# A change to a kernel

A Trainium2 kernel in raw Bass. Each change is traced through the code before it is run; then its result is given, and at the end why.

## The inputs

From the reference program:

~~~python
kernel_name = 'mk_macaron_d1_jaxref_r8_8792a2'
~~~

The reference program's inputs, by name, type and shape:

~~~text
L0_attn_hidden_states: float32 [8, 512, 128]
L0_attn_attention_mask: int32 [4, 512]
L0_attn_Wk: float32 [128, 128]
L0_attn_bk: float32 [128]
L0_attn_Wka: float32 [128, 128]
L0_attn_bka: float32 [128]
L0_attn_Wv: float32 [128, 128]
L0_attn_bv: float32 [128]
L0_attn_gamma: float32 [128]
L0_attn_beta: float32 [128]
L0_ffn_W_fc: float32 [512, 128]
L0_ffn_W_proj: float32 [128, 512]
~~~

## The kernel

This version passes the check below. Parts that the changes do not touch are left out, as marked.

~~~python
import math
from contextlib import ExitStack
import numpy as np
import concourse.bass as bass
from concourse import mybir
P = 128
F32 = mybir.dt.float32
F32R = mybir.dt.float32r
BF16 = mybir.dt.bfloat16
U8 = mybir.dt.uint8
ALU = mybir.AluOpType
ACT = mybir.ActivationFunctionType
AXIS = mybir.AxisListType
LN_EPS = 1e-5
SPIKE_DECAY, SPIKE_THRESHOLD, SPIKE_STEPS = 0.9, 1.0, 5
FF_JOBS = [("first", b) for b in range(7)] + \
          [("second", 0)] + \
          [("first", 7)] + \
          [("second", b) for b in range(1, 8)]
ATT_STEP = [3, 4, 5, 7, 8, 9, 10, 11]
CONTRACT_ORDER = (0, 1, 2, 3)
DVE_SQUARES = [(0,), ()]
NEXT_TO_LAST_DVE_SQUARES = (1,)
POOL_SQUARES = [(0,), (0,)]
SIGN_ADDS = [4, 0]
LAST_SQUARES = {"pool": (0,), "dve": (1, 2), "act": (3,)}
ATT_SETS = 3
class FeedForward:
    def __init__(self, i):
        self.layer, self.batch = FF_JOBS[i]
        self.index, self.lane, self.turn = i, i % 2, i // 2
# ... lines 32 to 40 left out
    def before(self, amount):
        return sum(amount(FeedForward(k)) for k in range(self.lane, self.index, 2))
def feed_forward(i):
    return [FeedForward(i)] if 0 <= i < len(FF_JOBS) else []
def attention(i):
    return [ATT_STEP.index(i)] if i in ATT_STEP else []
def spike_count(y):
    one = np.float32(SPIKE_THRESHOLD)
    mem, count = np.float32(0), 0
    for _ in range(SPIKE_STEPS):
        reset = np.float32(mem - one > 0)
        mem = np.float32(np.float32(np.float32(SPIKE_DECAY) * mem) + y) - reset * one
        count += int(mem - one > 0)
    return count
# ... lines 55 to 78 left out
    def after(value):
        return np.uint32(int(value.view(np.uint32)) + 1).view(np.float32)
    def stepped(scale, value, bias):
        return np.float32(float(scale) * float(value) + float(bias))
# ... lines 83 to 92 left out
def macaron_kernel(nc, x, wk, bk, wka, bka, wv, bv, gamma, beta, w_fc, w_proj, out):
    NB, S, D = x.shape
    NT = S // P
    FF = w_fc.shape[0]
    NC = FF // P
    HALF = S // 2
    assert D == P and S == 512 and FF == 512
    assert sorted(FF_JOBS) == sorted((l, b) for l in ("first", "second") for b in range(NB))
    for b in range(NB):
        assert FF_JOBS.index(("first", b)) + 3 <= ATT_STEP[b] <= FF_JOBS.index(("second", b)) - 3
    KEY_SCALE = float(1.0 / np.sqrt(np.float32(D)))
    SPIKE_LEVELS = spike_levels()
    LEVELS = [sign_form(level) for level in SPIKE_LEVELS]
    PAIRS = [pair_form(*SPIKE_LEVELS[0:2]), pair_form(*SPIKE_LEVELS[2:4])]
    NL = len(LEVELS)
    RESIDUAL_STEP = 0.5 / SPIKE_STEPS
    OFFSET = NL * RESIDUAL_STEP / 2
    WARM_UP, WARM_UP_TURN, WARM_UP_FIRST = 14, 8, 10
    STEPS = len(FF_JOBS) + 3
    FIRST_STEP = -3
    EPS_OF = {0: LN_EPS, 1: LN_EPS, "att": LN_EPS * LN_EPS / (1.0 + LN_EPS)}
    ATT_GAMMA_SCALE = 1.0 / math.sqrt(1.0 + LN_EPS)
    with ExitStack() as ctx:
        def sb(name, shape, dtype=F32):
            return ctx.enter_context(nc.sbuf_tensor(name, shape, dtype))
        def sem(name):
            return ctx.enter_context(nc.semaphore(name))
        def bank(name):
            return ctx.enter_context(nc.psum_tensor(name, [P, 512], F32))
        LANES = (0, 1)
        KINDS = (0, 1, "att")
        hidden = [bank(f"hidden{c}") for c in range(NC)]
        count_bank = hidden[NC - 1]
        work = [bank(f"work{l}") for l in LANES]
        att_work, att_value = bank("att_work"), bank("att_value")
        last_lane = (len(FF_JOBS) - 1) % 2
        y_tiles = [work[last_lane], att_work, att_value, hidden[0]]
        ident = sb("ident", [P, P])
        ident16 = sb("ident16", [P, P], BF16)
        ones = sb("ones", [P, S])
        minus_half = sb("minus_half", [P, NT])
        fc_raw = sb("fc_raw", [P, NC, P])
        proj_raw = sb("proj_raw", [P, NC, P])
        att_raw = sb("att_raw", [P, 3, P])
        vectors = sb("vectors", [P, 5])
        fc_hi = sb("fc_hi", [P, NC, P], F32R)
        fc_lo = sb("fc_lo", [P, NC, P], F32R)
        proj_t = sb("proj_t", [P, NC, P])
# ... lines 141 to 146 left out
        x_of = {k: [sb(f"x_{k}_{b}", [P, NT, P]) for b in range(NB)] for k in ("first", "att", "second", "out")}
        NEXT = {"first": "att", "second": "out"}
        stats = {k: sb(f"stats_{k}", [P, NT, 6]) for k in KINDS}
        moments = {k: sb(f"moments_{k}", [P, NT, 3]) for k in KINDS}
        neg_mean = {k: sb(f"neg_mean_{k}", [P, NT]) for k in KINDS}
        var_eps = {k: sb(f"var_eps_{k}", [P, NT]) for k in KINDS}
        rstd = {k: sb(f"rstd_{k}", [P, NT]) for k in KINDS}
        normed = {k: sb(f"normed_{k}", [P, NT, P]) for k in KINDS}
        in_hi = [sb(f"in_hi{l}", [P, S], F32R) for l in LANES]
        in_lo = [sb(f"in_lo{l}", [P, S], F32R) for l in LANES]
# ... lines 157 to 159 left out
        stairs = [sb(f"stairs{l}", [P, 3, S], U8) for l in LANES]
        sign_sum = [sb(f"sign_sum{l}", [P, S], BF16) for l in LANES]
# ... lines 162 to 170 left out
        attended = sb("attended", [P, S])
        zeros_made, ident_made, ident16_made = sem("zeros_made"), sem("ident_made"), sem("ident16_made")
        consts_made = sem("consts_made")
        x_loaded = [sem(f"x_loaded{b}") for b in range(NB)]
        fc_loaded, proj_loaded, att_loaded = sem("fc_loaded"), sem("proj_loaded"), sem("att_loaded")
        vectors_loaded = sem("vectors_loaded")
        fc_turned, proj_turned, att_turned = sem("fc_turned"), sem("proj_turned"), sem("att_turned")
        beta_mm = sem("beta_mm")
        fc_hi_made, fc_ready, proj_ready = sem("fc_hi_made"), sem("fc_ready"), sem("proj_ready")
# ... lines 180 to 183 left out
        def sems(name, kinds):
            return {k: sem(f"{name}_{k}") for k in kinds}
        stats_made, moments_made = sems("stats_made", KINDS), sems("moments_made", KINDS)
        ln_args_made, rstd_made = sems("ln_args_made", KINDS), sems("rstd_made", KINDS)
        normed_made = sems("normed_made", KINDS)
        turned, hi_made, lo_made = sems("turned", KINDS), sems("hi_made", KINDS), sems("lo_made", KINDS)
# ... lines 190 to 194 left out
        sign_sum_made = sems("sign_sum_made", LANES)
        x_made = sems("x_made", ("att", "second", "out"))
        y_tile_made, sign_tile_made = sem("y_tile_made"), sem("sign_tile_made")
        sum_tile_made, x_tile_made = sem("sum_tile_made"), sem("x_tile_made")
        key_mm, value_mm, key_made, att_mm = sem("key_mm"), sem("value_mm"), sem("key_made"), sem("att_mm")
        weight_made, sum_made, inv_made = sem("weight_made"), sem("sum_made"), sem("inv_made")
        share_made, share_key_made = sem("share_made"), sem("share_key_made")
        pooled_made, attended_made, attended_turned = sem("pooled_made"), sem("attended_made"), sem("attended_turned")
        def flat(tile):
            return tile[:].rearrange("p t d -> p (t d)")
        def wait_relu(engine, j, c):
            engine.wait_ge(relu_made[j.lane], NC * j.turn + c + 1)
        def wait_dve_square(engine, j, c):
            engine.wait_ge(squares_dve[j.lane], j.before(lambda k: len(k.dve_squares)) + j.dve_squares.index(c) + 1)
        x_tiles = x.rearrange("b (t p) d -> b p t d", p=P)
        out_tiles = out.rearrange("b (t p) d -> b p t d", p=P)
        block = ctx.enter_context(nc.Block())
        @block.sync
        def _(sp):
            sp.dma_start(x_of["first"][0][:], x_tiles[0]).then_inc(x_loaded[0], 16)
            sp.dma_start(proj_raw[:], w_proj.rearrange("d (c f) -> d c f", f=P)).then_inc(proj_loaded, 16)
            sp.dma_start(x_of["first"][1][:], x_tiles[1]).then_inc(x_loaded[1], 16)
            for k, w in enumerate((wk, wv, wka)):
                sp.dma_start(att_raw[:, k, :], w).then_inc(att_loaded, 16)
            sp.dma_start(x_of["first"][2][:], x_tiles[2]).then_inc(x_loaded[2], 16)
            for k, v in enumerate((bk, bv, bka, gamma, beta)):
                sp.dma_start(vectors[:, k:k + 1], v.rearrange("(p a) -> p a", a=1)).then_inc(vectors_loaded, 16)
            for b in range(3, NB):
                sp.dma_start(x_of["first"][b][:], x_tiles[b]).then_inc(x_loaded[b], 16)
            for b in range(NB - 1):
                sp.wait_ge(x_made["out"], b + 1)
                sp.dma_start(out_tiles[b], x_of["out"][b][:]).then_inc(out_stored, 16)
            for t in range(NT):
                sp.wait_ge(x_tile_made, t + 1)
                sp.dma_start(out_tiles[NB - 1][:, t, :], x_of["out"][NB - 1][:, t, :]).then_inc(out_stored, 16)
            sp.wait_ge(out_stored, 16 * (NB - 1 + NT))
        @block.gpsimd
        def _(pool):
            nc.gpsimd.memset(ident[:], 0.0).then_inc(zeros_made, 1)
            nc.gpsimd.memset(minus_half[:], -0.5).then_inc(zeros_made, 1)
            pool.wait_ge(zeros_made, 2)
            nc.gpsimd.affine_select(out=ident[:], in_=ident[:], compare_op=ALU.not_equal, fill=1.0,
                                    base=0, pattern=[[-1, P]], channel_multiplier=1).then_inc(ident_made, 1)
            def normalise(kind, turn, source, by_dve=False):
                pool.wait_ge(ln_args_made[kind], 2 * (turn + 1))
                nc.gpsimd.tensor_tensor(rstd[kind][:], var_eps[kind][:], minus_half[:],
                                        ALU.pow).then_inc(rstd_made[kind], 1)
                if by_dve:
                    return
                pool.wait_ge(rstd_made[kind], turn + 1)
                if turn:
                    pool.wait_ge(turned[kind], turn)
                for t in range(NT):
                    nc.gpsimd.tensor_scalar(normed[kind][:, t, :], source[:, t, :], neg_mean[kind][:, t:t + 1],
                                            rstd[kind][:, t:t + 1], ALU.add, ALU.mult).then_inc(normed_made[kind], 1)
            def ff_normalise(j):
                normalise(j.lane, j.turn, x_of[j.layer][j.batch], by_dve=j.index == 0)
            def att_normalise(b):
                normalise("att", b, x_of["att"][b])
            def ff_squares(j):
                for c in j.pool_squares:
                    wait_relu(pool, j, c)
                    nc.gpsimd.tensor_tensor(square[j.lane][:, c, :], relu[j.lane][:, c, :], relu[j.lane][:, c, :],
                                            ALU.mult).then_inc(squares_pool[j.lane], 1)
            def att_shares(b, half):
                cols = slice(half * HALF, (half + 1) * HALF)
                pool.wait_ge(inv_made, 2 * b + half + 1)
                if half == 0:
                    pool.wait_ge(key_made, b + 1)
                if b and half == 0:
                    pool.wait_ge(pooled_made, b)
                nc.gpsimd.tensor_tensor(share[:, cols], weight[b % ATT_SETS][:, cols], inv_sum[:, cols],
                                        ALU.mult).then_inc(share_made, 1)
                pool.wait_ge(share_made, 2 * b + half + 1)
                nc.gpsimd.tensor_tensor(share_key[:, cols], share[:, cols], key[b % ATT_SETS][:, cols],
                                        ALU.mult).then_inc(share_key_made, 1)
            for i in range(FIRST_STEP, STEPS):
                for b in attention(i - 1):
                    att_shares(b, 0)
                    att_shares(b, 1)
                for j in feed_forward(i + 2):
                    ff_normalise(j)
                for j in feed_forward(i + 1):
                    ff_squares(j)
                for b in attention(i + 2):
                    att_normalise(b)
        @block.scalar
        def _(act):
            act.dma_start(fc_raw[:], w_fc.rearrange("(c p) d -> p c d", p=P)).then_inc(fc_loaded, 16)
            def ff_hi(j):
                act.wait_ge(turned[j.lane], j.turn + 1)
                nc.scalar.activation(in_hi[j.lane][:], work[j.lane][:], ACT.Copy).then_inc(hi_made[j.lane], 1)
            def ff_relu(j, c):
                act.wait_ge(hidden_made[j.lane], NC * j.turn + c + 1)
                nc.scalar.activation(relu[j.lane][:, c, :], hidden[c][:], ACT.Relu).then_inc(relu_made[j.lane], 1)
            def ff_square(j, c):
                if c in j.act_squares:
                    wait_relu(act, j, c)
                    nc.scalar.activation(square[j.lane][:, c, :], relu[j.lane][:, c, :],
                                         ACT.Square).then_inc(squares_act[j.lane], 1)
# ... lines 295 to 302 left out
            def ff_sign(j, k):
                if j.is_last:
                    if k == 0:
                        last_signs()
                    return
                if k == 0:
                    act.wait_ge(y_made[j.lane], j.turn + 1)
                if k == 0 and j.turn:
                    act.wait_ge(count_made[j.lane], j.turn)
                if j.by_pairs:
                    if k < j.sign_parts:
                        func, (scale, bias) = ((ACT.Relu, PAIRS[0]), (ACT.Sign, LEVELS[4]), (ACT.Relu, PAIRS[1]))[k]
                        nc.scalar.activation(stairs[j.lane][:, k, :], work[j.lane][:], func, bias=bias,
                                             scale=scale).then_inc(signs_made[j.lane], 1)
                    return
                scale, bias = LEVELS[k]
                nc.scalar.activation(signs[j.lane][:, k, :], work[j.lane][:], ACT.Sign, bias=bias,
                                     scale=scale).then_inc(signs_made[j.lane], 1)
            def att_part_hi(b):
                act.wait_ge(turned["att"], b + 1)
                if b >= ATT_SETS:
                    act.wait_ge(value_mm, b - ATT_SETS + 1)
                nc.scalar.activation(att_hi[b % ATT_SETS][:], att_work[:], ACT.Copy).then_inc(hi_made["att"], 1)
# ... lines 326 to 333 left out
            def att_weight(b):
                act.wait_ge(att_mm, b + 1)
                if b == 0:
                    act.wait_ge(exp_bias_made, 1)
                nc.scalar.activation(weight[b % ATT_SETS][:], att_work[:], ACT.Exp, bias=exp_bias[:, 0:1],
                                     scale=KEY_SCALE).then_inc(weight_made, 1)
            act.wait_ge(fc_turned, 1)
            nc.scalar.activation(flat(fc_hi), hidden[2][:], ACT.Copy).then_inc(fc_hi_made, 1)
            act.wait_ge(proj_turned, 1)
            nc.scalar.activation(flat(proj_t), att_value[:], ACT.Copy).then_inc(proj_ready, 1)
            for i in range(FIRST_STEP, STEPS):
                for j in feed_forward(i - 1):
                    ff_sign(j, 0)
# ... lines 347 to 368 left out
                    ff_square(j, 3)
                for j in feed_forward(i + 1):
                    ff_hi(j)
                for b in attention(i + 1):
                    att_part_hi(b)
        @block.vector
        def _(dve):
            def layer_norm(kind, turn, source):
                for t in range(NT):
                    nc.vector.bn_stats(stats[kind][:, t, :], source[:, t, :]).then_inc(stats_made[kind], 1)
                for t in range(NT):
                    dve.wait_ge(stats_made[kind], NT * turn + t + 1)
                    nc.vector.bn_aggr(moments[kind][:, t, 0:2], stats[kind][:, t, :]).then_inc(moments_made[kind], 1)
                if turn:
                    dve.wait_ge(normed_made[kind], NT * turn)
                dve.wait_ge(moments_made[kind], NT * (turn + 1))
                if turn == 0:
                    dve.wait_ge(consts_made, 1 + len(KINDS))
                nc.vector.tensor_reduce(var_eps[kind][:], moments[kind][:, :, 1:3], AXIS.X,
                                        ALU.add).then_inc(ln_args_made[kind], 1)
                nc.vector.tensor_reduce(neg_mean[kind][:], moments[kind][:, :, 0:1], AXIS.X, ALU.add,
                                        negate=True).then_inc(ln_args_made[kind], 1)
            def ff_layer_norm(j):
                if j.layer == "first":
                    dve.wait_ge(x_loaded[j.batch], 16)
                else:
                    dve.wait_ge(x_made["second"], j.batch + 1)
                layer_norm(j.lane, j.turn, x_of[j.layer][j.batch])
            def att_layer_norm(b):
                dve.wait_ge(x_made["att"], b + 1)
                layer_norm("att", b, x_of["att"][b])
            def first_normalise(j):
                dve.wait_ge(rstd_made[j.lane], 1)
                for t in range(NT):
                    nc.vector.tensor_scalar(normed[j.lane][:, t, :], x_of[j.layer][j.batch][:, t, :],
                                            neg_mean[j.lane][:, t:t + 1], rstd[j.lane][:, t:t + 1], ALU.add,
                                            ALU.mult).then_inc(normed_made[j.lane], 1)
            def ff_lo(j):
                dve.wait_ge(hi_made[j.lane], j.turn + 1)
                nc.vector.tensor_tensor(in_lo[j.lane][:], work[j.lane][:], in_hi[j.lane][:].bitcast(F32),
                                        ALU.subtract).then_inc(lo_made[j.lane], 1)
            def att_part_lo(b):
                dve.wait_ge(hi_made["att"], b + 1)
                nc.vector.tensor_tensor(att_lo[b % ATT_SETS][:], att_work[:], att_hi[b % ATT_SETS][:].bitcast(F32),
                                        ALU.subtract).then_inc(lo_made["att"], 1)
            def ff_dve_square(j, c):
                if c in j.dve_squares:
                    wait_relu(dve, j, c)
                    nc.vector.tensor_tensor(square[j.lane][:, c, :], relu[j.lane][:, c, :], relu[j.lane][:, c, :],
                                            ALU.mult).then_inc(squares_dve[j.lane], 1)
            def last_tiles(j):
                for t in range(NT):
                    tokens = slice(t * P, (t + 1) * P)
                    dve.wait_ge(sign_tile_made, 3 * t + 2)
                    nc.vector.scalar_tensor_tensor(sign_sum[j.lane][:, tokens], stairs[j.lane][:, 0, tokens], 2.0,
                                                   stairs[j.lane][:, 1, tokens], ALU.min,
                                                   ALU.add).then_inc(sum_tile_made, 1)
                    dve.wait_ge(sign_tile_made, 3 * t + 3)
                    dve.wait_ge(sum_tile_made, 2 * t + 1)
                    nc.vector.scalar_tensor_tensor(sign_sum[j.lane][:, tokens], stairs[j.lane][:, 2, tokens], 2.0,
                                                   sign_sum[j.lane][:, tokens], ALU.min,
                                                   ALU.add).then_inc(sum_tile_made, 1)
                    dve.wait_ge(sum_tile_made, 2 * t + 2)
                    nc.vector.scalar_tensor_tensor(x_of["out"][j.batch][:, t, :], sign_sum[j.lane][:, tokens],
                                                   RESIDUAL_STEP, x_of["second"][j.batch][:, t, :], ALU.mult,
                                                   ALU.add).then_inc(x_tile_made, 1)
            def ff_sum_sign(j, k):
                if j.is_last:
                    if k == 1:
                        last_tiles(j)
                    return
                if j.by_pairs and k <= j.sign_adds:
                    dve.wait_ge(signs_made[j.lane], j.before(lambda other: other.sign_parts) + k + 1)
                    so_far = stairs[j.lane][:, 1, :]
                    if k > 1:
                        so_far = sign_sum[j.lane][:]
                        dve.wait_ge(sign_sum_made[j.lane], j.before(lambda other: other.sign_adds) + k - 1)
                    nc.vector.scalar_tensor_tensor(sign_sum[j.lane][:], stairs[j.lane][:, 2 * (k - 1), :], 2.0, so_far,
                                                   ALU.min, ALU.add).then_inc(sign_sum_made[j.lane], 1)
                elif k <= j.sign_adds:
                    dve.wait_ge(signs_made[j.lane], j.before(lambda other: other.sign_parts) + k + 1)
                    so_far = signs[j.lane][:, 0, :]
                    if k > 1:
                        so_far = sign_sum[j.lane][:]
                        dve.wait_ge(sign_sum_made[j.lane], j.before(lambda other: other.sign_adds) + k - 1)
                    nc.vector.tensor_tensor(sign_sum[j.lane][:], so_far, signs[j.lane][:, k, :],
                                            ALU.add).then_inc(sign_sum_made[j.lane], 1)
# ... lines 456 to 463 left out
            def att_sum(b):
                dve.wait_ge(weight_made, b + 1)
                nc.vector.tensor_tensor_scan(weight_sum[b % ATT_SETS][:], ones[:], weight[b % ATT_SETS][:], 0.0,
                                             ALU.mult, ALU.add).then_inc(sum_made, 1)
            def att_invert(b, half):
                cols = slice(half * HALF, (half + 1) * HALF)
                dve.wait_ge(sum_made, b + 1)
                if b and half == 0:
                    dve.wait_ge(share_made, 2 * b)
                nc.vector.reciprocal(inv_sum[:, cols], weight_sum[b % ATT_SETS][:, cols]).then_inc(inv_made, 1)
            def att_pool(b):
                dve.wait_ge(share_key_made, 2 * (b + 1))
                nc.vector.tensor_tensor_scan(pooled[:], ones[:], share_key[:], 0.0, ALU.mult,
                                             ALU.add).then_inc(pooled_made, 1)
            def att_product(b):
                dve.wait_ge(pooled_made, b + 1)
                dve.wait_ge(value_mm, b + 1)
                if b:
                    dve.wait_ge(attended_turned, b)
                nc.vector.scalar_tensor_tensor(attended[:], att_value[:], kv_bias[:, 1:2], pooled[:],
                                               ALU.add, ALU.mult).then_inc(attended_made, 1)
            def att_add(b):
                dve.wait_ge(attended_turned, b + 1)
                offset = OFFSET * sum(not FeedForward(FF_JOBS.index((layer, b))).by_pairs
                                      for layer in ("first", "second"))
                nc.vector.scalar_tensor_tensor(flat(x_of["second"][b]), att_value[:], offset, flat(x_of["att"][b]),
                                               ALU.add, ALU.add).then_inc(x_made["second"], 1)
            def fc_split_ident():
                dve.wait_ge(ident_made, 1)
                nc.vector.tensor_copy(ident16[:], ident[:]).then_inc(ident16_made, 1)
            def fc_low_part():
                dve.wait_ge(fc_hi_made, 1)
                nc.vector.tensor_tensor(flat(fc_lo), hidden[2][:], flat(fc_hi).bitcast(F32),
                                        ALU.subtract).then_inc(fc_ready, 1)
            def attention_weights():
                dve.wait_ge(att_turned, 1)
                nc.vector.tensor_copy(flat(att_t), att_work[:, 0:3 * P]).then_inc(att_copied, 1)
                dve.wait_ge(att_copied, 1)
                dve.wait_ge(vectors_loaded, 16 * 5)
                nc.vector.tensor_scalar(att_w[:, 0:2, :], att_t[:, 0:2, :], vectors[:, 3:4], ATT_GAMMA_SCALE,
                                        ALU.mult, ALU.mult).then_inc(att_w_made, 1)
# ... lines 505 to 515 left out
            def attention_exp_bias():
                dve.wait_ge(exp_bias_mm, 1)
                nc.vector.tensor_scalar(exp_bias[:], att_value[:, 2:3], vectors[:, 2:3], KEY_SCALE, ALU.add,
                                        ALU.mult).then_inc(exp_bias_made, 1)
# ... lines 520 to 522 left out
            for i in range(FIRST_STEP, STEPS):
# ... lines 524 to 538 left out
                    if j.index == 0:
                        ff_lo(j)
                for j in feed_forward(i + 1):
                    ff_layer_norm(j)
                    if j.index == 0:
                        fc_split_ident()
                        first_normalise(j)
                for j in feed_forward(i - 2):
                    ff_sum_sign(j, 3)
                    ff_sum_sign(j, 4)
# ... lines 549 to 560 left out
                    att_layer_norm(b)
                for j in feed_forward(i):
                    ff_dve_square(j, 0)
                if i == -1:
                    fc_low_part()
                if i == 0:
                    attention_weights()
                if i == 1:
# ... lines 569 to 572 left out
        def _(pe):
            def product(dst, w_hi, w_lo, x_hi, x_lo, wait_lo=None):
                nc.tensor.matmul(dst, w_lo, x_hi, start=True, stop=False)
                nc.tensor.matmul(dst, w_hi, x_hi, start=False, stop=False)
                if wait_lo:
                    pe.wait_ge(*wait_lo)
                return nc.tensor.matmul(dst, w_hi, x_lo, start=False, stop=True)
            def ff_turn(j):
                if j.turn:
                    pe.wait_ge(signs_made[j.lane], j.before(lambda other: other.sign_parts))
                for t in range(NT):
                    pe.wait_ge(normed_made[j.lane], NT * j.turn + t + 1)
                    last = nc.tensor.transpose(work[j.lane][:, t * P:(t + 1) * P], normed[j.lane][:, t, :], ident[:])
                last.then_inc(turned[j.lane], 1)
            def ff_expand(j, c):
                if c == 0:
                    pe.wait_ge(hi_made[j.lane], j.turn + 1)
                for last in feed_forward(j.index - 1):
                    wait_relu(pe, last, c)
                if hidden[c] is count_bank:
                    for last in feed_forward(j.index - 2):
                        pe.wait_ge(x_made[NEXT[last.layer]], last.batch + 1)
                product(hidden[c][:], fc_hi[:, c, :], fc_lo[:, c, :], in_hi[j.lane][:],
                        in_lo[j.lane][:], (lo_made[j.lane], j.turn + 1) if c == 0 else None
                        ).then_inc(hidden_made[j.lane], 1)
            def wait_square(j, c):
                if c in j.dve_squares:
                    wait_dve_square(pe, j, c)
                elif c in j.act_squares:
                    made = j.before(lambda k: len(k.act_squares)) + j.act_squares.index(c) + 1
                    pe.wait_ge(squares_act[j.lane], made)
                else:
                    made = j.before(lambda k: len(k.pool_squares)) + j.pool_squares.index(c) + 1
                    pe.wait_ge(squares_pool[j.lane], made)
            def ff_contract(j, c):
                if j.index == 0:
                    pe.wait_ge(proj_ready, 1)
                if j.is_last:
                    if c == 0:
                        wait_square(j, 0)
                        for t in range(NT):
                            last_contract(j, t, 0)
                    return
                wait_square(j, c)
                mm = nc.tensor.matmul(work[j.lane][:], proj_t[:, c, :], square[j.lane][:, c, :],
                                      start=(c == CONTRACT_ORDER[0]), stop=(c == CONTRACT_ORDER[-1]))
                if c == CONTRACT_ORDER[-1]:
                    mm.then_inc(y_made[j.lane], 1)
            def last_contract(j, t, c):
                if c == 0 and y_tiles[t] is att_work:
                    pe.wait_ge(key_made, NB)
                if c == 0 and y_tiles[t] is att_value:
                    pe.wait_ge(x_made["second"], NB)
                mm = nc.tensor.matmul(y_tiles[t][:, 0:P], square[j.lane][:, c, t * P:(t + 1) * P], proj_t[:, c, :],
                                      start=(c == 0), stop=(c == NC - 1))
                if c == NC - 1:
                    mm.then_inc(y_tile_made, 1)
            def last_contract_tiles(j):
                for t in range(NT):
                    for c in range(1, NC):
                        if t == 0:
                            wait_square(j, c)
                        last_contract(j, t, c)
            def ff_count(j):
                if j.is_last:
                    return
                addends = [sign_sum[j.lane][:]] if j.sign_adds else [signs[j.lane][:, 0, :]]
                if not j.by_pairs:
                    addends += [signs[j.lane][:, k, :] for k in range(j.sign_adds + 1, NL)]
                if j.sign_adds:
                    pe.wait_ge(sign_sum_made[j.lane], j.before(lambda other: other.sign_adds) + j.sign_adds)
                if not j.by_pairs and j.sign_adds < NL - 1:
                    pe.wait_ge(signs_made[j.lane], j.before(lambda other: other.sign_parts) + NL)
                for last in feed_forward(j.index + 1):
                    wait_relu(pe, last, NC - 1)
                for t in range(NT):
                    tokens = slice(t * P, (t + 1) * P)
                    for k, addend in enumerate(addends):
                        last = nc.tensor.matmul(count_bank[:, tokens], addend[:, tokens], ident16[:],
                                                start=(k == 0), stop=(k == len(addends) - 1))
                last.then_inc(count_made[j.lane], 1)
            def att_turn(b):
                if b:
                    pe.wait_ge(key_made, b)
                for t in range(NT):
                    pe.wait_ge(normed_made["att"], NT * b + t + 1)
                    last = nc.tensor.transpose(att_work[:, t * P:(t + 1) * P], normed["att"][:, t, :], ident[:])
                last.then_inc(turned["att"], 1)
            def att_mm_of(b, which, dst):
                return product(dst, att_w_hi[:, which, :], att_w_lo[:, which, :],
                               att_hi[b % ATT_SETS][:], att_lo[b % ATT_SETS][:])
            def att_key_attention(b):
                pe.wait_ge(lo_made["att"], b + 1)
                att_mm_of(b, 2, att_work[:]).then_inc(att_mm, 1)
            def att_keys(b):
                pe.wait_ge(weight_made, b + 1)
                att_mm_of(b, 0, att_work[:]).then_inc(key_mm, 1)
            def att_values(b):
                if b:
                    pe.wait_ge(x_made["second"], b)
                att_mm_of(b, 1, att_value[:]).then_inc(value_mm, 1)
            def att_turn_back(b):
                pe.wait_ge(attended_made, b + 1)
                for t in range(NT):
                    last = nc.tensor.transpose(att_value[:, t * P:(t + 1) * P], attended[:, t * P:(t + 1) * P], ident[:])
                last.then_inc(attended_turned, 1)
# ... lines 679 to 682 left out
            for c in range(NC):
                last = nc.tensor.transpose(hidden[2][:, c * P:(c + 1) * P], fc_raw[:, c, :], ident[:])
            last.then_inc(fc_turned, 1)
            pe.wait_ge(proj_loaded, 16)
            for c in range(NC):
                last = nc.tensor.transpose(att_value[:, c * P:(c + 1) * P], proj_raw[:, c, :], ident[:])
            last.then_inc(proj_turned, 1)
            for _ in range(WARM_UP_TURN):
                nc.tensor.transpose(hidden[0][:, 0:P], ident[:], ident[:])
            for i in range(FIRST_STEP, STEPS):
                for j in feed_forward(i):
                    ff_turn(j)
                for j in feed_forward(i - 1):
                    ff_contract(j, 2)
                for b in attention(i):
                    att_turn(b)
# ... lines 699 to 707 left out
                if i == 0:
                    for _ in range(WARM_UP_FIRST):
                        nc.tensor.transpose(hidden[0][:, 0:P], ident[:], ident[:])
                    pe.wait_ge(fc_ready, 1)
                for j in feed_forward(i):
                    ff_expand(j, 0)
                for b in attention(i):
# ... lines 715 to 746 left out
_INS = ["L0_attn_hidden_states", "L0_attn_Wk", "L0_attn_bk", "L0_attn_Wka", "L0_attn_bka", "L0_attn_Wv",
        "L0_attn_bv", "L0_attn_gamma", "L0_attn_beta", "L0_ffn_W_fc", "L0_ffn_W_proj"]
def kernel(**inputs):
# ... lines 750 to 755 left out
    for name in _INS:
        a = _np.ascontiguousarray(inputs[name])
        arrays[f"in_{name}_dram"] = a
        args.append(nc.dram_tensor(f"in_{name}_dram", a.shape, _mybir.dt.from_np(a.dtype), kind="ExternalInput").ap())
    shape = inputs["L0_attn_hidden_states"].shape
    out = nc.dram_tensor("out_0_dram", shape, _mybir.dt.float32, kind="ExternalOutput").ap()
# ... lines 762 to 765 left out
~~~

## The check

Each version is built for the chip and then run in the instruction-level simulator with its race detector on. The run must end, and the outputs must be finite and agree with the reference within bounds. A version can fail by a data race, a semaphore race, a deadlock, NaN or inf, wrong values, a read of memory that it has not written, or a refusal by the build. The simulator fills memory that was never written with NaN and refuses most reads of bytes that still belong to an earlier tile.

## Change 1, to the kernel above

~~~diff
--- before.py
+++ after.py
@@ -95,7 +95,7 @@
     NT = S // P
     FF = w_fc.shape[0]
     NC = FF // P
-    HALF = S // 2
+    HALF, HALF_TILES = S // 2, NT // 2
     assert D == P and S == 512 and FF == 512
     assert sorted(FF_JOBS) == sorted((l, b) for l in ("first", "second") for b in range(NB))
     for b in range(NB):
@@ -107,7 +107,7 @@
     NL = len(LEVELS)
     RESIDUAL_STEP = 0.5 / SPIKE_STEPS
     OFFSET = NL * RESIDUAL_STEP / 2
-    WARM_UP, WARM_UP_TURN, WARM_UP_FIRST = 14, 8, 10
+    WARM_UP, WARM_UP_TURN, WARM_UP_HALF, WARM_UP_FIRST = 14, 3, 4, 2
     STEPS = len(FF_JOBS) + 3
     FIRST_STEP = -3
     EPS_OF = {0: LN_EPS, 1: LN_EPS, "att": LN_EPS * LN_EPS / (1.0 + LN_EPS)}
@@ -171,7 +171,10 @@
         attended = sb("attended", [P, S])
         zeros_made, ident_made, ident16_made = sem("zeros_made"), sem("ident_made"), sem("ident16_made")
         consts_made = sem("consts_made")
-        x_loaded = [sem(f"x_loaded{b}") for b in range(NB)]
+        first_tile_loaded = [sem(f"first_tile_loaded{t}") for t in range(NT)]
+        x_loaded = {b: sem(f"x_loaded{b}") for b in range(1, NB)}
+        first_args_made, first_rstd_made = sem("first_args_made"), sem("first_rstd_made")
+        first_turned, first_hi_made, first_fc_ready = sem("first_turned"), sem("first_hi_made"), sem("first_fc_ready")
         fc_loaded, proj_loaded, att_loaded = sem("fc_loaded"), sem("proj_loaded"), sem("att_loaded")
         vectors_loaded = sem("vectors_loaded")
         fc_turned, proj_turned, att_turned = sem("fc_turned"), sem("proj_turned"), sem("att_turned")
@@ -195,7 +198,7 @@
         sign_sum_made = sems("sign_sum_made", LANES)
         x_made = sems("x_made", ("att", "second", "out"))
         y_tile_made, sign_tile_made = sem("y_tile_made"), sem("sign_tile_made")
-        sum_tile_made, x_tile_made = sem("sum_tile_made"), sem("x_tile_made")
+        first_pair_added, sum_tile_made, x_tile_made = sem("first_pair_added"), sem("sum_tile_made"), sem("x_tile_made")
         key_mm, value_mm, key_made, att_mm = sem("key_mm"), sem("value_mm"), sem("key_made"), sem("att_mm")
         weight_made, sum_made, inv_made = sem("weight_made"), sem("sum_made"), sem("inv_made")
         share_made, share_key_made = sem("share_made"), sem("share_key_made")
@@ -211,8 +214,8 @@
         block = ctx.enter_context(nc.Block())
         @block.sync
         def _(sp):
-            sp.dma_start(x_of["first"][0][:], x_tiles[0]).then_inc(x_loaded[0], 16)
-            sp.dma_start(proj_raw[:], w_proj.rearrange("d (c f) -> d c f", f=P)).then_inc(proj_loaded, 16)
+            for t in range(NT):
+                sp.dma_start(x_of["first"][0][:, t, :], x_tiles[0][:, t, :]).then_inc(first_tile_loaded[t], 16)
             sp.dma_start(x_of["first"][1][:], x_tiles[1]).then_inc(x_loaded[1], 16)
             for k, w in enumerate((wk, wv, wka)):
                 sp.dma_start(att_raw[:, k, :], w).then_inc(att_loaded, 16)
@@ -235,12 +238,17 @@
             pool.wait_ge(zeros_made, 2)
             nc.gpsimd.affine_select(out=ident[:], in_=ident[:], compare_op=ALU.not_equal, fill=1.0,
                                     base=0, pattern=[[-1, P]], channel_multiplier=1).then_inc(ident_made, 1)
-            def normalise(kind, turn, source, by_dve=False):
+            def first_inverse_deviation(j):
+                pool.wait_ge(first_args_made, 2)
+                nc.gpsimd.tensor_tensor(rstd[j.lane][:, 0:HALF_TILES], var_eps[j.lane][:, 0:HALF_TILES],
+                                        minus_half[:, 0:HALF_TILES], ALU.pow).then_inc(first_rstd_made, 1)
+                pool.wait_ge(ln_args_made[j.lane], 2)
+                nc.gpsimd.tensor_tensor(rstd[j.lane][:, HALF_TILES:NT], var_eps[j.lane][:, HALF_TILES:NT],
+                                        minus_half[:, HALF_TILES:NT], ALU.pow).then_inc(rstd_made[j.lane], 1)
+            def normalise(kind, turn, source):
                 pool.wait_ge(ln_args_made[kind], 2 * (turn + 1))
                 nc.gpsimd.tensor_tensor(rstd[kind][:], var_eps[kind][:], minus_half[:],
                                         ALU.pow).then_inc(rstd_made[kind], 1)
-                if by_dve:
-                    return
                 pool.wait_ge(rstd_made[kind], turn + 1)
                 if turn:
                     pool.wait_ge(turned[kind], turn)
@@ -248,7 +256,10 @@
                     nc.gpsimd.tensor_scalar(normed[kind][:, t, :], source[:, t, :], neg_mean[kind][:, t:t + 1],
                                             rstd[kind][:, t:t + 1], ALU.add, ALU.mult).then_inc(normed_made[kind], 1)
             def ff_normalise(j):
-                normalise(j.lane, j.turn, x_of[j.layer][j.batch], by_dve=j.index == 0)
+                if j.index == 0:
+                    first_inverse_deviation(j)
+                else:
+                    normalise(j.lane, j.turn, x_of[j.layer][j.batch])
             def att_normalise(b):
                 normalise("att", b, x_of["att"][b])
             def ff_squares(j):
@@ -281,7 +292,18 @@
         @block.scalar
         def _(act):
             act.dma_start(fc_raw[:], w_fc.rearrange("(c p) d -> p c d", p=P)).then_inc(fc_loaded, 16)
+            act.dma_start(proj_raw[:], w_proj.rearrange("d (c f) -> d c f", f=P)).then_inc(proj_loaded, 16)
+            def first_hi(j):
+                act.wait_ge(first_turned, 1)
+                nc.scalar.activation(in_hi[j.lane][:, 0:HALF], work[j.lane][:, 0:HALF],
+                                     ACT.Copy).then_inc(first_hi_made, 1)
+                act.wait_ge(turned[j.lane], 1)
+                nc.scalar.activation(in_hi[j.lane][:, HALF:S], work[j.lane][:, HALF:S],
+                                     ACT.Copy).then_inc(hi_made[j.lane], 1)
             def ff_hi(j):
+                if j.index == 0:
+                    first_hi(j)
+                    return
                 act.wait_ge(turned[j.lane], j.turn + 1)
                 nc.scalar.activation(in_hi[j.lane][:], work[j.lane][:], ACT.Copy).then_inc(hi_made[j.lane], 1)
             def ff_relu(j, c):
@@ -339,8 +361,9 @@
                                      scale=KEY_SCALE).then_inc(weight_made, 1)
             act.wait_ge(fc_turned, 1)
             nc.scalar.activation(flat(fc_hi), hidden[2][:], ACT.Copy).then_inc(fc_hi_made, 1)
-            act.wait_ge(proj_turned, 1)
-            nc.scalar.activation(flat(proj_t), att_value[:], ACT.Copy).then_inc(proj_ready, 1)
+            def proj_copy():
+                act.wait_ge(proj_turned, 1)
+                nc.scalar.activation(flat(proj_t), att_value[:], ACT.Copy).then_inc(proj_ready, 1)
             for i in range(FIRST_STEP, STEPS):
                 for j in feed_forward(i - 1):
                     ff_sign(j, 0)
@@ -369,6 +392,8 @@
                     ff_square(j, 3)
                 for j in feed_forward(i + 1):
                     ff_hi(j)
+                    if j.index == 0:
+                        proj_copy()
                 for b in attention(i + 1):
                     att_part_hi(b)
         @block.vector
@@ -388,6 +413,24 @@
                                         ALU.add).then_inc(ln_args_made[kind], 1)
                 nc.vector.tensor_reduce(neg_mean[kind][:], moments[kind][:, :, 0:1], AXIS.X, ALU.add,
                                         negate=True).then_inc(ln_args_made[kind], 1)
+            def first_layer_norm(j, half):
+                tiles = range(half * HALF_TILES, (half + 1) * HALF_TILES)
+                of = slice(tiles[0], tiles[-1] + 1)
+                made = ln_args_made[j.lane] if half else first_args_made
+                for t in tiles:
+                    dve.wait_ge(first_tile_loaded[t], 16)
+                    nc.vector.bn_stats(stats[j.lane][:, t, :],
+                                       x_of[j.layer][j.batch][:, t, :]).then_inc(stats_made[j.lane], 1)
+                for t in tiles:
+                    dve.wait_ge(stats_made[j.lane], t + 1)
+                    nc.vector.bn_aggr(moments[j.lane][:, t, 0:2], stats[j.lane][:, t, :]).then_inc(moments_made[j.lane], 1)
+                dve.wait_ge(moments_made[j.lane], tiles[-1] + 1)
+                if half == 0:
+                    dve.wait_ge(consts_made, 1 + len(KINDS))
+                nc.vector.tensor_reduce(var_eps[j.lane][:, of], moments[j.lane][:, of, 1:3], AXIS.X,
+                                        ALU.add).then_inc(made, 1)
+                nc.vector.tensor_reduce(neg_mean[j.lane][:, of], moments[j.lane][:, of, 0:1], AXIS.X, ALU.add,
+                                        negate=True).then_inc(made, 1)
             def ff_layer_norm(j):
                 if j.layer == "first":
                     dve.wait_ge(x_loaded[j.batch], 16)
@@ -397,13 +440,15 @@
             def att_layer_norm(b):
                 dve.wait_ge(x_made["att"], b + 1)
                 layer_norm("att", b, x_of["att"][b])
-            def first_normalise(j):
-                dve.wait_ge(rstd_made[j.lane], 1)
-                for t in range(NT):
+            def first_normalise(j, half):
+                dve.wait_ge(rstd_made[j.lane] if half else first_rstd_made, 1)
+                for t in range(half * HALF_TILES, (half + 1) * HALF_TILES):
                     nc.vector.tensor_scalar(normed[j.lane][:, t, :], x_of[j.layer][j.batch][:, t, :],
                                             neg_mean[j.lane][:, t:t + 1], rstd[j.lane][:, t:t + 1], ALU.add,
                                             ALU.mult).then_inc(normed_made[j.lane], 1)
             def ff_lo(j):
+                if j.index == 0:
+                    dve.wait_ge(first_hi_made, 1)
                 dve.wait_ge(hi_made[j.lane], j.turn + 1)
                 nc.vector.tensor_tensor(in_lo[j.lane][:], work[j.lane][:], in_hi[j.lane][:].bitcast(F32),
                                         ALU.subtract).then_inc(lo_made[j.lane], 1)
@@ -416,22 +461,32 @@
                     wait_relu(dve, j, c)
                     nc.vector.tensor_tensor(square[j.lane][:, c, :], relu[j.lane][:, c, :], relu[j.lane][:, c, :],
                                             ALU.mult).then_inc(squares_dve[j.lane], 1)
+            def last_first_pair(j, t):
+                tokens = slice(t * P, (t + 1) * P)
+                dve.wait_ge(sign_tile_made, 3 * t + 2)
+                nc.vector.scalar_tensor_tensor(sign_sum[j.lane][:, tokens], stairs[j.lane][:, 0, tokens], 2.0,
+                                               stairs[j.lane][:, 1, tokens], ALU.min,
+                                               ALU.add).then_inc(first_pair_added, 1)
+            def last_second_pair(j, t):
+                tokens = slice(t * P, (t + 1) * P)
+                dve.wait_ge(sign_tile_made, 3 * t + 3)
+                dve.wait_ge(first_pair_added, t + 1)
+                nc.vector.scalar_tensor_tensor(sign_sum[j.lane][:, tokens], stairs[j.lane][:, 2, tokens], 2.0,
+                                               sign_sum[j.lane][:, tokens], ALU.min,
+                                               ALU.add).then_inc(sum_tile_made, 1)
+            def last_add(j, t):
+                tokens = slice(t * P, (t + 1) * P)
+                dve.wait_ge(sum_tile_made, t + 1)
+                nc.vector.scalar_tensor_tensor(x_of["out"][j.batch][:, t, :], sign_sum[j.lane][:, tokens],
+                                               RESIDUAL_STEP, x_of["second"][j.batch][:, t, :], ALU.mult,
+                                               ALU.add).then_inc(x_tile_made, 1)
             def last_tiles(j):
                 for t in range(NT):
-                    tokens = slice(t * P, (t + 1) * P)
-                    dve.wait_ge(sign_tile_made, 3 * t + 2)
-                    nc.vector.scalar_tensor_tensor(sign_sum[j.lane][:, tokens], stairs[j.lane][:, 0, tokens], 2.0,
-                                                   stairs[j.lane][:, 1, tokens], ALU.min,
-                                                   ALU.add).then_inc(sum_tile_made, 1)
-                    dve.wait_ge(sign_tile_made, 3 * t + 3)
-                    dve.wait_ge(sum_tile_made, 2 * t + 1)
-                    nc.vector.scalar_tensor_tensor(sign_sum[j.lane][:, tokens], stairs[j.lane][:, 2, tokens], 2.0,
-                                                   sign_sum[j.lane][:, tokens], ALU.min,
-                                                   ALU.add).then_inc(sum_tile_made, 1)
-                    dve.wait_ge(sum_tile_made, 2 * t + 2)
-                    nc.vector.scalar_tensor_tensor(x_of["out"][j.batch][:, t, :], sign_sum[j.lane][:, tokens],
-                                                   RESIDUAL_STEP, x_of["second"][j.batch][:, t, :], ALU.mult,
-                                                   ALU.add).then_inc(x_tile_made, 1)
+                    last_first_pair(j, t)
+                    if t:
+                        last_add(j, t - 1)
+                    last_second_pair(j, t)
+                last_add(j, NT - 1)
             def ff_sum_sign(j, k):
                 if j.is_last:
                     if k == 1:
@@ -491,9 +546,12 @@
             def fc_split_ident():
                 dve.wait_ge(ident_made, 1)
                 nc.vector.tensor_copy(ident16[:], ident[:]).then_inc(ident16_made, 1)
-            def fc_low_part():
+            def first_fc_low_part():
                 dve.wait_ge(fc_hi_made, 1)
-                nc.vector.tensor_tensor(flat(fc_lo), hidden[2][:], flat(fc_hi).bitcast(F32),
+                nc.vector.tensor_tensor(fc_lo[:, 0, :], hidden[2][:, 0:P], fc_hi[:, 0, :].bitcast(F32),
+                                        ALU.subtract).then_inc(first_fc_ready, 1)
+            def other_fc_low_parts():
+                nc.vector.tensor_tensor(flat(fc_lo)[:, P:FF], hidden[2][:, P:FF], flat(fc_hi)[:, P:FF].bitcast(F32),
                                         ALU.subtract).then_inc(fc_ready, 1)
             def attention_weights():
                 dve.wait_ge(att_turned, 1)
@@ -539,10 +597,16 @@
                     if j.index == 0:
                         ff_lo(j)
                 for j in feed_forward(i + 1):
-                    ff_layer_norm(j)
                     if j.index == 0:
+                        first_layer_norm(j, 0)
                         fc_split_ident()
-                        first_normalise(j)
+                        first_layer_norm(j, 1)
+                        first_normalise(j, 0)
+                        first_fc_low_part()
+                        first_normalise(j, 1)
+                        other_fc_low_parts()
+                    else:
+                        ff_layer_norm(j)
                 for j in feed_forward(i - 2):
                     ff_sum_sign(j, 3)
                     ff_sum_sign(j, 4)
@@ -561,8 +625,6 @@
                     att_layer_norm(b)
                 for j in feed_forward(i):
                     ff_dve_square(j, 0)
-                if i == -1:
-                    fc_low_part()
                 if i == 0:
                     attention_weights()
                 if i == 1:
@@ -583,8 +645,22 @@
                 for t in range(NT):
                     pe.wait_ge(normed_made[j.lane], NT * j.turn + t + 1)
                     last = nc.tensor.transpose(work[j.lane][:, t * P:(t + 1) * P], normed[j.lane][:, t, :], ident[:])
+                    if j.index == 0 and t == HALF_TILES - 1:
+                        last.then_inc(first_turned, 1)
+                        for _ in range(WARM_UP_HALF):
+                            nc.tensor.transpose(hidden[0][:, 0:P], ident[:], ident[:])
                 last.then_inc(turned[j.lane], 1)
+            def turn_proj():
+                pe.wait_ge(proj_loaded, 16)
+                for c in range(NC):
+                    last = nc.tensor.transpose(att_value[:, c * P:(c + 1) * P], proj_raw[:, c, :], ident[:])
+                last.then_inc(proj_turned, 1)
             def ff_expand(j, c):
+                if j.index == 0 and c == 0:
+                    pe.wait_ge(first_hi_made, 1)
+                    pe.wait_ge(first_fc_ready, 1)
+                if j.index == 0 and c == 1:
+                    pe.wait_ge(fc_ready, 1)
                 if c == 0:
                     pe.wait_ge(hi_made[j.lane], j.turn + 1)
                 for last in feed_forward(j.index - 1):
@@ -628,11 +704,13 @@
                 if c == NC - 1:
                     mm.then_inc(y_tile_made, 1)
             def last_contract_tiles(j):
-                for t in range(NT):
-                    for c in range(1, NC):
-                        if t == 0:
-                            wait_square(j, c)
-                        last_contract(j, t, c)
+                order = [(0, 1), (1, 1), (0, 2), (0, 3), (1, 2), (1, 3), (2, 1), (2, 2), (2, 3), (3, 1), (3, 2), (3, 3)]
+                waited = set()
+                for t, c in order:
+                    if c not in waited:
+                        wait_square(j, c)
+                        waited.add(c)
+                    last_contract(j, t, c)
             def ff_count(j):
                 if j.is_last:
                     return
@@ -683,15 +761,13 @@
             for c in range(NC):
                 last = nc.tensor.transpose(hidden[2][:, c * P:(c + 1) * P], fc_raw[:, c, :], ident[:])
             last.then_inc(fc_turned, 1)
-            pe.wait_ge(proj_loaded, 16)
-            for c in range(NC):
-                last = nc.tensor.transpose(att_value[:, c * P:(c + 1) * P], proj_raw[:, c, :], ident[:])
-            last.then_inc(proj_turned, 1)
             for _ in range(WARM_UP_TURN):
                 nc.tensor.transpose(hidden[0][:, 0:P], ident[:], ident[:])
             for i in range(FIRST_STEP, STEPS):
                 for j in feed_forward(i):
                     ff_turn(j)
+                    if j.index == 0:
+                        turn_proj()
                 for j in feed_forward(i - 1):
                     ff_contract(j, 2)
                 for b in attention(i):
@@ -708,7 +784,6 @@
                 if i == 0:
                     for _ in range(WARM_UP_FIRST):
                         nc.tensor.transpose(hidden[0][:, 0:P], ident[:], ident[:])
-                    pe.wait_ge(fc_ready, 1)
                 for j in feed_forward(i):
                     ff_expand(j, 0)
                 for b in attention(i):
~~~

### Trace

1. Hunks in diff order.
   - Constants: `HALF_TILES` = 2; warm-up counts become 3, 4 and 2.
   - Semaphores: `first_tile_loaded[0..3]` replaces `x_loaded[0]`, and `x_loaded` becomes a dict over 1..7. Added are `first_args_made`, `first_rstd_made`, `first_turned`, `first_hi_made`, `first_fc_ready`, `first_pair_added`.
   - sync: batch 0 arrives in four tile DMAs; the `proj_raw` load moves to the scalar queue.
   - gpsimd: job 0's pow is split into columns 0:2 and 2:4 of `rstd[0]`.
   - scalar: `first_hi` copies `work[0]` in two halves; `proj_copy` moves after `ff_hi(0)`.
   - vector: `first_layer_norm`, `first_normalise` by half, `fc_lo` in two parts, the last tiles reordered.
   - tensor: `first_turned` in `ff_turn`, four warm-ups into `hidden[0]`, `turn_proj` after `ff_turn(0)`, new waits in `ff_expand`, a new order in `last_contract_tiles`.

2. Loads. `first_tile_loaded[t]` each get one DMA of 16, and `dve.wait_ge(first_tile_loaded[t], 16)` precedes each `bn_stats`. Does any printed line still use `x_loaded[0]`? `ff_layer_norm` does so only for "first" with batch 0, which is job 0, and job 0 now takes `first_layer_norm`. The sync loops use 1, 2 and 3..7. The later reader in `ff_add` is left out.

3. Layer norm counts, lane 0. Half 0: `stats_made` reaches 1, 2; aggregates wait for 1, 2; the reduce waits `moments_made` 2 and `consts_made` 4. The two reduces bring `first_args_made` to 2. Half 1: `stats_made` 3, 4, `moments_made` 4, `ln_args_made[0]` 2. Does a later job see the old totals? Job 2 (lane 0, turn 1) uses `NT * turn` = 4 for `normed_made`, 8 for moments, and 4 for `ln_args_made`; job 0 left 4, 4 and 2. They match.

4. Pool. The first pow waits `first_args_made` 2, the second `ln_args_made` 2. They write disjoint columns of `rstd[0]`, and `minus_half` was covered by `pool.wait_ge(zeros_made, 2)`. `rstd_made[0]` ends at 1, so turn 1's wait for 2 is consistent. DVE's half 0 reads `rstd` columns 0:2 after `first_rstd_made` 1, half 1 after `rstd_made` 1. `neg_mean` was written by DVE itself, and the same-engine order comes through the pool semaphores, which require both reduces complete.

5. Does the DVE sequence block? It runs `first_layer_norm(0)`, `fc_split_ident`, `first_layer_norm(1)`, `first_normalise(0)`, `first_fc_low_part`, `first_normalise(1)`, `other_fc_low_parts`. The only outside waits are the tiles, `ident_made`, the pool and `fc_hi_made`. ACT makes `fc_hi_made` in its first compute instruction after `fc_turned`, which PE gives before its step loop. No cycle.

6. `fc_lo`. Part 0 writes `fc_lo[:, 0, :]` from `hidden[2][:, 0:P]`; the rest writes columns 128:512, and `hidden[2]` is already covered by the earlier `fc_hi_made` wait on DVE. PE: `ff_expand(0, 0)` waits `first_fc_ready` 1, and `c == 1` waits `fc_ready` 1. Could PE overwrite `hidden[2]` before DVE reads it? Chunk 2 would do so after that `c == 1` wait if issued in chunk order; the `c` = 1..3 call sites are left out. Warm-ups write only `hidden[0]`, another bank. Each subtraction has one PSUM input, within the VectorE limit.

7. `first_hi`. PE puts `first_turned` on tile 1's transpose; matmuls complete in program order, so columns 0:256 are written. ACT reads them into `in_hi[0][:, 0:256]`, then waits `turned` 1 and copies the rest. `ff_lo(0)` and `ff_expand(0, 0)` wait both `first_hi_made` and `hi_made`, and `lo_made` closes the last product. Values are covered.

8. Bank question in the same place: PE, after four warm-ups, waits `normed_made[0]` 3 and transposes into `work[0][:, 256:384]`, while ACT may still read `work[0][:, 0:256]`. No wait makes PE await `first_hi_made` before tile 2. The bytes are disjoint but the bank is one. The Trainium skill's PSUM page says that two engines in one bank and quadrant at once collide even at disjoint columns. So no semaphore closes this.

9. How likely is overlap? Between tile 1 and tile 3's normalisation DVE runs `first_fc_low_part`, a PSUM subtraction of 128 columns, then `first_normalise` for tile 2. By the skill's cycle tables these are roughly 258 ns and at least 126 ns. ACT's copy is about (172 + 256)/1.2 = 357 ns, started after tile 1's transpose. PE meanwhile does four warm-ups, then tile 2 once it is normalised. The margin is narrow and may go either way; the byte ranges never meet. This item remains open: it matters if the race check works by bank.

10. `proj`. ACT at i = -1 runs `ff_hi(0)` then `proj_copy`, waiting `proj_turned`. PE gives it after `ff_turn(0)`, whose inputs come from DVE, not from `proj_copy`. `turn_proj` waits `proj_loaded` 16 from ACT's early DMA. No cycle. `hi_made` no longer implies that `att_value` was copied; who next writes `att_value`? The bias matmuls are in omitted lines. `ff_contract` for job 0 waits `proj_ready`, and as `c == 2` is issued at i = 1, chunks 0 and 1 must come earlier if `CONTRACT_ORDER` holds, so PE is likely held before the later bias work. The exact line is unseen.

11. Warm-ups inside `ff_turn` do not rebind `last`, so `turned` goes on tile 3. `hidden[0]` has no reader until `hidden_made`, after the later `ff_expand(0, 0)`.

12. Last tiles. DVE order: first pair 0, second pair 0, first pair 1, add 0, second pair 1, ..., add 3. Second pair t waits `first_pair_added` t+1; add t waits `sum_tile_made` t+1. For t = 3 both reach 4. `sign_sum` slices are disjoint per t. `last_signs` is left out; the printed waits on `sum_tile_made` are all renumbered.

13. `last_contract_tiles`: the order finishes tiles as 0, 1, 2, 3 at `c == 3`, so `y_tile_made` keeps its meaning. Chunk waits occur at first use: (0, 1), (0, 2), (0, 3). Each tile has its own bank, so the interleaved groups do not clear one another's bits; start remains on `c == 0`.

14. Weighing. Counts, values and deadlock are closed on the printed lines. The riskiest new access is ACT's read of `work[0][:, 0:HALF]` beside PE's write to columns 256 onward. For bytes it is closed by `last.then_inc(first_turned, 1)` and the disjoint slices; for the bank it is ordered only by timing. The forecast is a pass, narrowly, with a PSUM bank conflict as the leading way to fail.

Verdict before the run: it passes the check (chance of passing: 58 in 100).

### Result

The version failed with a data race.

~~~text
PsumBankConflict: PSUM bank conflict (core 0): PE WRITE(work0) and the earlier Activation READ(work0) both use PSUM bank 4, partitions 0-31, and nothing orders them: the earlier instruction is Activation instruction #4 and engine PE is only synchronized with Activation instructions through #3.
Prior Instruction I-394 : ACT Activation wait:S[first_turned]>=1 out=[dt.float32r@in_hi0_set:[[512, 128], [1, 256]]] in=[dt.float32@work0_set:[[512, 128], [1, 256]], 0, 1, 0] func=ActivationFunctionType.Copy  update:S[first_hi_made]++1
Current Instruction I-1618 :  PE Matmult wait:S[normed_made_0]>=3 out=[dt.float32@work0_set+256:[[512, 128], [1, 128]]] in=[dt.float32@ident_set:[[128, 128], [1, 128]], dt.float32@normed_0_set+256:[[512, 128], [1, 128]]] start_tensor_calc=True stop_tensor_calc=True is_transpose=True tile_size=(128, 128) tile_position=(0, 0) 
~~~

## Why change 1 failed

Another version passed the same check. Against the failing version:

~~~diff
--- before.py
+++ after.py
@@ -125,6 +125,7 @@
         count_bank = hidden[NC - 1]
         work = [bank(f"work{l}") for l in LANES]
         att_work, att_value = bank("att_work"), bank("att_value")
+        first_second_half = hidden[1]
         last_lane = (len(FF_JOBS) - 1) % 2
         y_tiles = [work[last_lane], att_work, att_value, hidden[0]]
         ident = sb("ident", [P, P])
@@ -174,7 +175,8 @@
         first_tile_loaded = [sem(f"first_tile_loaded{t}") for t in range(NT)]
         x_loaded = {b: sem(f"x_loaded{b}") for b in range(1, NB)}
         first_args_made, first_rstd_made = sem("first_args_made"), sem("first_rstd_made")
-        first_turned, first_hi_made, first_fc_ready = sem("first_turned"), sem("first_hi_made"), sem("first_fc_ready")
+        first_turned, first_hi_made, first_lo_made = sem("first_turned"), sem("first_hi_made"), sem("first_lo_made")
+        first_fc_ready = sem("first_fc_ready")
         fc_loaded, proj_loaded, att_loaded = sem("fc_loaded"), sem("proj_loaded"), sem("att_loaded")
         vectors_loaded = sem("vectors_loaded")
         fc_turned, proj_turned, att_turned = sem("fc_turned"), sem("proj_turned"), sem("att_turned")
@@ -298,7 +300,7 @@
                 nc.scalar.activation(in_hi[j.lane][:, 0:HALF], work[j.lane][:, 0:HALF],
                                      ACT.Copy).then_inc(first_hi_made, 1)
                 act.wait_ge(turned[j.lane], 1)
-                nc.scalar.activation(in_hi[j.lane][:, HALF:S], work[j.lane][:, HALF:S],
+                nc.scalar.activation(in_hi[j.lane][:, HALF:S], first_second_half[:, HALF:S],
                                      ACT.Copy).then_inc(hi_made[j.lane], 1)
             def ff_hi(j):
                 if j.index == 0:
@@ -446,9 +448,18 @@
                     nc.vector.tensor_scalar(normed[j.lane][:, t, :], x_of[j.layer][j.batch][:, t, :],
                                             neg_mean[j.lane][:, t:t + 1], rstd[j.lane][:, t:t + 1], ALU.add,
                                             ALU.mult).then_inc(normed_made[j.lane], 1)
+            def first_half_lo(j):
+                dve.wait_ge(first_hi_made, 1)
+                nc.vector.tensor_tensor(in_lo[j.lane][:, 0:HALF], work[j.lane][:, 0:HALF],
+                                        in_hi[j.lane][:, 0:HALF].bitcast(F32),
+                                        ALU.subtract).then_inc(first_lo_made, 1)
             def ff_lo(j):
                 if j.index == 0:
-                    dve.wait_ge(first_hi_made, 1)
+                    dve.wait_ge(hi_made[j.lane], 1)
+                    nc.vector.tensor_tensor(in_lo[j.lane][:, HALF:S], first_second_half[:, HALF:S],
+                                            in_hi[j.lane][:, HALF:S].bitcast(F32),
+                                            ALU.subtract).then_inc(lo_made[j.lane], 1)
+                    return
                 dve.wait_ge(hi_made[j.lane], j.turn + 1)
                 nc.vector.tensor_tensor(in_lo[j.lane][:], work[j.lane][:], in_hi[j.lane][:].bitcast(F32),
                                         ALU.subtract).then_inc(lo_made[j.lane], 1)
@@ -604,6 +615,7 @@
                         first_normalise(j, 0)
                         first_fc_low_part()
                         first_normalise(j, 1)
+                        first_half_lo(j)
                         other_fc_low_parts()
                     else:
                         ff_layer_norm(j)
@@ -644,7 +656,8 @@
                     pe.wait_ge(signs_made[j.lane], j.before(lambda other: other.sign_parts))
                 for t in range(NT):
                     pe.wait_ge(normed_made[j.lane], NT * j.turn + t + 1)
-                    last = nc.tensor.transpose(work[j.lane][:, t * P:(t + 1) * P], normed[j.lane][:, t, :], ident[:])
+                    bank_of = first_second_half if j.index == 0 and t >= HALF_TILES else work[j.lane]
+                    last = nc.tensor.transpose(bank_of[:, t * P:(t + 1) * P], normed[j.lane][:, t, :], ident[:])
                     if j.index == 0 and t == HALF_TILES - 1:
                         last.then_inc(first_turned, 1)
                         for _ in range(WARM_UP_HALF):
@@ -659,6 +672,7 @@
                 if j.index == 0 and c == 0:
                     pe.wait_ge(first_hi_made, 1)
                     pe.wait_ge(first_fc_ready, 1)
+                    pe.wait_ge(first_lo_made, 1)
                 if j.index == 0 and c == 1:
                     pe.wait_ge(fc_ready, 1)
                 if c == 0:
~~~

Job 0's transposes and its copy share one PSUM bank. In `ff_turn`, tile 1 carries `last.then_inc(first_turned, 1)`; ACT then reads `work[j.lane][:, 0:HALF]` (I-394). PE goes on to tile 2, which waits only for `normed_made` 3 and writes columns 256 to 383 of `work0` (I-1618). DVE makes that third normalised tile without waiting for `first_hi_made`, so PE knows ACT only through #3 (likely the `fc_hi` copy, reached through `fc_hi_made`), while the read is #4. Both touch bank 4, partitions 0-31.

The deciding rule, in the message and on the Trainium skill's PSUM page, is that bank and quadrant count, not bytes. In the passing kernel `ff_hi` waited for `turned`, set only after all four transposes.

The repair cures it. `bank_of` sends tiles 2 and 3 to `hidden[1]`, and the second-half copy and subtraction read there. The split subtraction adds `first_half_lo`, and `ff_expand` now waits `first_lo_made`. Chunk 1 can reuse `hidden[1]` because the chunk 0 product already waits for `lo_made`.

A chip would be harmed whenever the two overlap: the skill gives `PSUM_COLLISION` and wrong read data, disjoint columns included. Whether they overlap on a chip was not run.

The trace in hindsight. Step 8 had the pair, the missing wait and the skill's rule: "So no semaphore closes this." Step 9 then left it open: "it matters if the race check works by bank", and step 14 forecast a pass. It assumed, unchecked, that disjoint bytes or a timing margin might satisfy the check. Of its sums, 258 and 357 ns recount correctly and the 126 ns should be 127 ((58 + 64)/0.96), but timing orders nothing. Following `normed_made` 3 back through `first_normalise(j, 1)` to `rstd_made` and `ln_args_made` shows no dependence on `first_hi_made`; that was enough to forecast the race.

Step 14 is right that the bytes are closed by the disjoint slices, but its "ordered only by timing" for the bank means that nothing orders the pair. The `att_value` question in step 10 is untouched by the repair, and that version passed.

To carry over. When a change lets one engine start reading part of a PSUM tile while TensorE still has later parts of that tile to write, check for a semaphore path from the read to the next write in the same bank and quadrant; disjoint columns and estimated timing do not order them.
